# A change to a kernel

A Trainium2 kernel in raw Bass. Each change is traced through the code before it is run; then its result is given, and at the end why.

## The inputs

From the reference program:

~~~python
kernel_name = 'mk_macaron_d1_jaxref_r4_e17090'
_drawn_inputs = setup_inputs
def setup_inputs(seed: int=0):
    np.random.seed(seed)
    _w = jnp.asarray
    def _L0_attn_setup():
        import jax, jax.numpy as jnp
        import numpy as np
        H = 16
        def _alibi_slopes(n):
            start = 2.0 ** (-2.0 ** (-(np.log2(n) - 3)))
            return np.array([start * start ** i for i in range(n)], dtype=np.float32)
        key = jax.random.key(seed)
        ks = jax.random.split(key, 6)
        B, L, C = (2, 512, 256)
        scale = 0.02
        return {'q': jax.random.normal(ks[0], (B, L, C), dtype=jnp.float32), 'Wq': jax.random.normal(ks[1], (C, C), dtype=jnp.float32) * scale, 'Wk': jax.random.normal(ks[2], (C, C), dtype=jnp.float32) * scale, 'Wv': jax.random.normal(ks[3], (C, C), dtype=jnp.float32) * scale, 'Wo': jax.random.normal(ks[4], (C, C), dtype=jnp.float32) * scale, 'bo': jax.random.normal(ks[5], (C,), dtype=jnp.float32) * scale}
    _L0_attn_in = _L0_attn_setup()
    def _L0_ffn_setup():
        import jax, jax.numpy as jnp
        import numpy as np
        DIM = 256
        HIDDEN = 768
        SCALE = 1.0 / 127.0
        def _dequant(w_int, dtype):
            return w_int.astype(dtype) * jnp.asarray(SCALE, dtype)
        key = jax.random.key(seed)
        k_x, k_g, k_u, k_d = jax.random.split(key, 4)
        x = jax.random.normal(k_x, (4, 512, DIM), dtype=jnp.float32)
        w_gate = jax.random.randint(k_g, (HIDDEN, DIM), -127, 128, dtype=jnp.int32)
        w_up = jax.random.randint(k_u, (HIDDEN, DIM), -127, 128, dtype=jnp.int32)
        w_down = jax.random.randint(k_d, (DIM, HIDDEN), -127, 128, dtype=jnp.int32)
        return {'x': x, 'w_gate': w_gate, 'w_up': w_up, 'w_down': w_down}
    _L0_ffn_in = _L0_ffn_setup()
    _d = {'L0_attn_q': _L0_attn_in['q'], 'L0_attn_Wq': _L0_attn_in['Wq'], 'L0_attn_Wk': _L0_attn_in['Wk'], 'L0_attn_Wv': _L0_attn_in['Wv'], 'L0_attn_Wo': _L0_attn_in['Wo'], 'L0_attn_bo': _L0_attn_in['bo'], 'L0_ffn_w_gate': _L0_ffn_in['w_gate'], 'L0_ffn_w_up': _L0_ffn_in['w_up'], 'L0_ffn_w_down': _L0_ffn_in['w_down']}
    _x0 = _d['L0_attn_q']
    _d['L0_attn_q'] = jax.random.normal(jax.random.fold_in(jax.random.key(seed), 1), (8, 512, 256), dtype=_x0.dtype)
    del _x0
    return _d
def setup_inputs(seed=0):
    import zlib
    import numpy as np
    out = dict(_drawn_inputs(seed))
    spreads = {}
    factors = {'L0_attn_Wq': 35.652,
     'L0_attn_Wk': 35.332,
     'L0_attn_Wv': 34.73,
     'L0_attn_Wo': 34.803,
     'L0_attn_bo': 64.0}
    for name, (base, spread) in spreads.items():
        noise = np.random.default_rng([zlib.crc32(name.encode()), seed]).standard_normal(out[name].shape)
        drawn = base * np.exp(spread * noise) if base else spread * noise
        out[name] = jnp.asarray(drawn.astype(out[name].dtype))
    for name, factor in factors.items():
        out[name] = (out[name] * factor).astype(out[name].dtype)
    return out
~~~

## The kernel

This version passes the check below. Parts that the changes do not touch are left out, as marked.

~~~python
from contextlib import ExitStack
import numpy as np
import concourse.bass as bass
from concourse import mybir
F32 = mybir.dt.float32
F32R = mybir.dt.float32r
I32 = mybir.dt.int32
ALU = mybir.AluOpType
ACT = mybir.ActivationFunctionType
P = 128
B, L, C = 8, 512, 256
H, D = 16, 16
FF = 768
TT = L // P
KC = C // P
FT = FF // P
QH = 4
NQ = H // QH
STEPS = 2 * TT
LEAD = 12
SEG = 64
NSEG = L // SEG
ROW_BIAS = 4 * D
ROW_MAX = ROW_BIAS + 4 * NSEG
ROWS = ROW_MAX + 2
DEQ = float(np.float32(1.0 / 127.0))
EXACT = 4096.0
EPS = 1e-5
MAGIC = float(0x5F3759DF)
NEWTON = 3
LINKS = 3 + 3 * NEWTON
LN_OPS = TT + TT + LINKS
def slopes():
    start = 2.0 ** (-2.0 ** (-(np.log2(H) - 3)))
    return np.array([start * start ** i for i in range(H)], dtype=np.float32)
def hi_lo(a):
    a = np.asarray(a, np.float32)
    u = a.view(np.uint32)
    hi = ((u + 0x7FF + ((u >> 12) & 1)) & np.uint32(0xFFFFF000)).view(np.float32)
    return hi, a - hi
# ... lines 41 to 60 left out
    return {"q_bias": qb, "k_bias": kb, "diag_table": diag, "eye_table": np.eye(P, dtype=np.float32)}
FILLS = {
    (0, 3): "heads3_prev", (0, 4): "turn1_prev", (0, 5): "max1", (0, 6): "xt0_next", (0, 7): "xt1_next",
    (1, 0): "qk0_next", (1, 1): "qk1_next", (1, 2): "qk2_next", (1, 3): "heads0", (1, 4): "qk3_next",
    (1, 5): "max2", (1, 6): "v0_next", (1, 7): "out0_prev",
    (2, 0): "v1_next", (2, 1): "out1_prev", (2, 3): "heads1", (2, 5): "max3", (2, 6): "turn0",
    (3, 3): "heads2", (3, 5): "max0_next",
}
ALL_FILLS = list(FILLS.values())
FILLS_BEFORE = ["qk0_next", "qk1_next", "qk2_next", "qk3_next", "v0_next", "v1_next", "max0_next"]
FIRST_FILLS = [f for f in ALL_FILLS if not f.endswith("_prev")]
LAST_FILLS = [f for f in ALL_FILLS if not f.endswith("_next") or f.startswith("xt")]
TAIL_FILLS = ["heads3_prev", "turn1_prev", "out0_prev", "out1_prev"]
def fill_no(b, name):
    if isinstance(b, int):
        if b < 0:
            return FILLS_BEFORE.index(name)
        if b == 0:
            return len(FILLS_BEFORE) + FIRST_FILLS.index(name)
        if b >= B - 1:
            until = len(FILLS_BEFORE) + len(FIRST_FILLS) + (B - 2) * len(ALL_FILLS)
            if b == B - 1:
                return until + LAST_FILLS.index(name)
            return until + len(LAST_FILLS) + TAIL_FILLS.index(name)
    return b * len(ALL_FILLS) + (
        len(FILLS_BEFORE) + len(FIRST_FILLS) - len(ALL_FILLS) + ALL_FILLS.index(name))
HI_KINDS = ("xt", "qk", "turn")
def hi_no(b, name):
    def of(fills):
        return [f for f in fills if f.startswith(HI_KINDS)]
    before, firsts, mids, lasts, tails = map(of, (FILLS_BEFORE, FIRST_FILLS, ALL_FILLS, LAST_FILLS, TAIL_FILLS))
    if isinstance(b, int):
        if b < 0:
            return before.index(name)
        if b == 0:
            return len(before) + firsts.index(name)
        if b >= B - 1:
            until = len(before) + len(firsts) + (B - 2) * len(mids)
            return until + (lasts.index(name) if b == B - 1 else len(lasts) + tails.index(name))
    return b * len(mids) + (len(before) + len(firsts) - len(mids) + mids.index(name))
def build_program(nc, d_x, d_wgu, d_wdn, d_watt, d_bo, d_qb, d_kb, d_diag, d_eye, d_out):
    d_parts = nc.dram_tensor("parts_scratch", (2, P, 2 * 2 * L), F32).ap()
    with ExitStack() as ctx:
        def sem(name):
            return ctx.enter_context(nc.semaphore(name))
        cursor = [-(-nc.sbuf_base // 32) * 32]
        def sb(name, shape, dt=F32, at=None):
            size = 4 * int(np.prod(shape[1:]))
            offset = cursor[0] if at is None else at
            if at is None:
                cursor[0] += -(-size // 32) * 32
            assert offset + size <= nc.sbuf_usable_end
            return nc.alloc_sbuf_tensor_at(name, shape, dt, offset=offset)
        def here():
            return cursor[0]
# ... lines 116 to 120 left out
        wqkv = sb("wqkv", [P, 2, KC, 3 * C], F32R)
# ... lines 122 to 125 left out
        q_aug = sb("q_aug", [P, H, L], F32R)
        wgu_i = sb("wgu_i", [P, KC, 2 * FF], I32, at=here())
        wdn_i = sb("wdn_i", [P, FT, C], I32, at=here() + 4 * KC * 2 * FF)
        k_aug = sb("k_aug", [P, H, L], F32R)
        v_aug = sb("v_aug", [P, TT, H, 2 * D])
        xn = sb("xn", [P, TT, C])
        xnt = sb("xnt", [P, 2, KC, L], F32R)
        row_max = sb("row_max", [P, 2, TT, QH])
# ... lines 134 to 153 left out
        heads = sb("heads", [P, TT, C])
        att_t = sb("att_t", [P, 2, KC, L], F32R)
        max_row = sb("max_row", [2 * QH, L], F32R)
        ps = ctx.enter_context(nc.psum_tensor("ps", [P, 8, L], F32))
        scores_at, max_at, pv, misc = 0, 4, ps[:, 6, :], ps[:, 7, :]
# ... lines 159 to 165 left out
        ln_step, xn_ready = sem("ln_step"), sem("xn_ready")
# ... lines 167 to 169 left out
        filled, drained, hi_ready = sem("filled"), sem("drained"), sem("hi_ready")
        s1_done, s1_used = sem("s1_done"), sem("s1_used")
        neg_hi, neg_ready = sem("neg_hi"), sem("neg_ready")
        aug_done = [sem(f"aug_done{n}") for n in range(NQ)]
        parts_out = sem("parts_out")
        max_moved = sem("max_moved")
        st_done, exp_done, fixed = sem("st_done"), sem("exp_done"), sem("fixed")
        pv_done, heads_t_ready, den_ready, v_ready = (sem(n) for n in ("pv_done", "heads_t_ready", "den_ready", "v_ready"))
        block = ctx.enter_context(nc.Block())
        def wait(eng, s, value):
            if not (isinstance(value, int) and value <= 0):
                eng.wait_ge(s, value)
        def turns(eng, body):
            body(0)
            with eng.Fori(1, B - 1) as b:
                body(b)
            body(B - 1)
        def first(b):
            return isinstance(b, int) and b == 0
        def last(b):
            return isinstance(b, int) and b == B - 1
        def fills_of(b):
            return FIRST_FILLS if first(b) else LAST_FILLS if last(b) else ALL_FILLS
        def x_of(b, tile, n=1):
            at = b * (TT * C) + tile * C
            return x_sb[:, bass.ds(at, n * C)]
        def fill_parts(b, name):
            base = name.split("_")[0]
            seq = b + 1 if name.endswith("_next") else b - 1 if name.endswith("_prev") else b
            return seq, base[:-1], int(base[-1])
        @block.sync
        def _(sp):
# ... lines 202 to 211 left out
            def put_parts(half):
                sp.dma_start(d_parts[half], parts[:, half, :, :, :].rearrange("p a b t -> p (a b t)").bitcast(F32)
                             ).then_inc(parts_out, 16)
            def get_rows(quad, count):
                sp.wait_ge(parts_out, 16 * count)
                half = quad // 2
                these = slice(QH * (quad % 2), QH * (quad % 2 + 1))
                for rep in range(2):
                    for part in range(2):
                        for is_k, aug, r in ((0, q_aug, (2 * rep + part) * D), (1, k_aug, (2 * part + rep) * D)):
                            src = d_parts[half].rearrange("(h d) (a b t) -> d h a b t", d=D, a=2, b=2)
                            sp.dma_start(aug[r:r + D, quad * QH:(quad + 1) * QH, :].bitcast(F32),
                                         src[:, these, is_k, part, :]).then_inc(aug_done[quad], 16)
            def move_max(quad, made):
                sp.wait_ge(drained, made + 1)
                for part in range(2):
                    sp.dma_start(q_aug[ROW_MAX + part:ROW_MAX + part + 1, quad * QH:(quad + 1) * QH, :].bitcast(F32),
                                 max_row[part * QH:(part + 1) * QH, :].bitcast(F32)).then_inc(max_moved, 16)
            for half in range(2):
                sp.wait_ge(drained, fill_no(-1, f"qk{2 * half + 1}_next") + 1)
                put_parts(half)
                for quad in (2 * half, 2 * half + 1):
                    get_rows(quad, half + 1)
            move_max(0, fill_no(-1, "max0_next"))
            def turn(b):
                for n in range(NQ):
                    if n + 1 < NQ:
                        move_max(n + 1, fill_no(b, f"max{n + 1}"))
                    elif not last(b):
                        move_max(0, fill_no(b, "max0_next"))
                    if not last(b):
                        steps = STEPS + 4 if n == 0 else (n + 1) * STEPS
                        sp.wait_ge(st_done, b * (NQ * STEPS) + steps)
                        if n < 2:
                            put_parts(n)
                        get_rows(n, 2 * b + (3 if n == 0 else 4))
            turns(sp, turn)
            def store(b):
                sp.wait_ge(ffn[1]["y_used"], 2 * b + 2)
                sp.dma_start(d_out[b], x_of(b, 0, TT)).then_inc(stored, 16)
            for b in range(B):
                store(b)
            sp.wait_ge(stored, 16 * B)
        @block.gpsimd
        def _(pool):
            pool.wait_ge(w_seen, 3)
            nc.gpsimd.partition_all_reduce(w_top[:, :], w_max[:, 2:3], P, bass.bass_isa.ReduceOp.max).then_inc(w_reduced, 1)
            pool.wait_ge(w_ready, 2)
            pool.wait_ge(watt_ready, 1)
            pool.dma_start(q_aug[ROW_BIAS:ROW_MAX, :, :], d_qb).then_inc(aug_in, 16)
            pool.dma_start(k_aug[ROW_BIAS:ROWS, :, :],
                           d_kb.rearrange("r (o t) -> r o t", o=1).to_broadcast([ROWS - ROW_BIAS, H, L])
# ... lines 264 to 266 left out
            def split_hidden(w, b):
                s = ffn[w]
                for f in range(FT):
                    pool.wait_ge(s["hid_hi"], FT * b + f + 1)
                    nc.gpsimd.tensor_tensor(hid_r[:, 1, f, :], hid[:, f % 2, :], hid_r[:, 0, f, :].bitcast(F32),
                                            ALU.subtract).then_inc(s["hid_lo"], 1)
            turns(pool, lambda b: split_hidden(0, b))
            def place_v(b, quad):
                nc.gpsimd.tensor_copy(
                    v_aug[:, :, quad * QH:(quad + 1) * QH, 0:D],
                    v_new[:, :, quad * QH * D:(quad + 1) * QH * D].rearrange("p t (g d) -> p t g d", g=QH),
                ).then_inc(v_ready, 1)
            pool.wait_ge(drained, fill_no(-1, "v1_next") + 1)
            for quad in range(3):
                place_v(0, quad)
            pool.wait_ge(att_in, 16 * 2)
            def add_bo(b):
                pool.wait_ge(xn_ready, TT * (B + b) + TT)
                for tile in range(TT):
                    nc.gpsimd.tensor_tensor(x_of(b, tile), x_of(b, tile), bo[:], ALU.add).then_inc(bo_added, 1)
            add_bo(0)
            def turn(b):
                for n in range(NQ):
                    for s in range(STEPS):
                        kt, pair = s // 2, s % 2
                        g = b * (NQ * STEPS) + n * STEPS + s
                        if (n, s) == (0, 3) and not first(b):
                            pool.wait_ge(pv_done, b * (NQ * TT))
                        if (n, s) == (2, 4) and not last(b):
                            pool.wait_ge(pv_done, b * (NQ * TT) + 2 * TT)
                            pool.wait_ge(drained, fill_no(b, "v1_next") + 1)
                        if (n, s) == (3, 4) and not last(b):
                            pool.wait_ge(pv_done, b * (NQ * TT) + 3 * TT)
                        pool.wait_ge(exp_done, g + 1)
                        tile = probs[:, kt % 2, 2 * pair:2 * pair + 2, kt * P:(kt + 1) * P]
                        nc.gpsimd.tensor_tensor(tile, tile, diag[:, n * QH + 2 * pair:n * QH + 2 * pair + 2, :],
                                                ALU.mult).then_inc(fixed, 1)
                        if (n, s) == (0, 3):
                            place_v(b, 3)
                        if not last(b):
                            if (n, s) == (1, 0):
                                add_bo(b + 1)
                            if (n, s) == (2, 4):
                                place_v(b + 1, 0)
                                place_v(b + 1, 1)
                            if (n, s) == (3, 4):
                                place_v(b + 1, 2)
# ... lines 314 to 316 left out
        def _(act):
            def ffn_turn(w, b):
                s = ffn[w]
                def hidden_hi(f):
                    act.wait_ge(s["hid_ready"], FT * b + f + 1)
                    if f == 0:
                        wait(act, s["y_done"], 2 * b)
                    nc.scalar.copy(hid_r[:, 0, f, :], hid[:, f % 2, :]).then_inc(s["hid_hi"], 1)
                for f in range(FT):
                    act.wait_ge(s["gate_done"], FT * b + f + 1)
                    wait(act, s["hid_ready"], FT * b + f - 1)
                    nc.scalar.activation(gated[:, f % 2, :], ps[:, gate_at + f % 2, :], ACT.Silu, scale=DEQ
                                         ).then_inc(s["gated_ready"], 1)
                    if f >= 1:
                        hidden_hi(f - 1)
                hidden_hi(FT - 1)
                if not (w == 1 and last(b)):
                    turned(w, b + 1)
            def turned(w, b):
                s = ffn[w]
                for k in range(KC):
                    act.wait_ge(s["turned"], 2 * b + k + 1 - 2 * w)
                    nc.scalar.copy(xnt[:, 0, k, :], ps[:, turn_at + k, :]).then_inc(s["xnt_hi"], 1)
# ... lines 340 to 346 left out
            def drain(b, name):
                at = fill_no(b, name)
                seq, kind, part = fill_parts(b, name)
                if kind in ("heads", "out"):
                    return
                act.wait_ge(filled, at + 1)
                if kind == "xt":
                    nc.scalar.copy(xnt[:, 0, part, :], misc).then_inc(hi_ready, 1)
                elif kind == "qk":
                    half, is_k = part // 2, part % 2
                    if not (isinstance(seq, int) and seq == 0):
                        act.wait_ge(parts_out, 16 * 2 * seq)
                    nc.scalar.activation(parts[:, half, is_k, 0, :], misc, ACT.Copy,
                                         scale=1.0 if is_k else D ** -0.5).then_inc(hi_ready, 1)
                elif kind == "v":
                    if not (isinstance(seq, int) and seq == 0):
                        act.wait_ge(v_ready, NQ * seq)
                    nc.scalar.copy(v_new[:, 2 * part:2 * part + 2, :], misc_tiles).then_inc(drained, 1)
                elif kind == "max":
                    quad_no = seq * NQ + part
                    wait(act, max_moved, quad_no * (16 * 2))
                    nc.scalar.copy(max_row[:, :], misc[0:2 * QH, :]).then_inc(drained, 1)
                elif kind == "turn":
                    nc.scalar.copy(att_t[:, 0, part, :], misc).then_inc(hi_ready, 1)
            for name in FILLS_BEFORE:
                drain(-1, name)
            def take_heads(quad_no):
                act.wait_ge(pv_done, (quad_no + 1) * TT)
                nc.scalar.copy(heads_t[:, :], pv).then_inc(heads_t_ready, 1)
            def turn(b):
                for n in range(NQ):
                    for s in range(STEPS):
                        kt, pair = s // 2, s % 2
                        quad_no = b * NQ + n
                        g = quad_no * STEPS + s
                        act.wait_ge(st_done, g + 1)
                        wait(act, pv_done, quad_no * TT + kt - 1)
                        at = scores_at + 2 * pair
                        nc.scalar.activation(probs[:, kt % 2, 2 * pair:2 * pair + 2, :], ps[:, at:at + 2, :],
                                             ACT.Exp).then_inc(exp_done, 1)
                        if s == 2 and not (first(b) and n == 0):
                            take_heads(quad_no - 1)
                        name = FILLS.get((n, s))
                        if name in fills_of(b):
                            drain(b, name)
# ... lines 392 to 397 left out
        def _(dve):
            def ln_stats(no, b, tile):
                nc.vector.bn_stats(stats[:, tile, :], x_of(b, tile)).then_inc(ln_step, 1)
            def ln_gather(no, b):
                for tile in range(TT):
                    nc.vector.bn_aggr(mean_var[:, tile, :], stats[:, tile, :]).then_inc(ln_step, 1)
            def ln_links(no, which):
                for link in which:
                    dve.wait_ge(ln_step, no * LN_OPS + 2 * TT + link)
                    if link == 0:
                        ins = nc.vector.tensor_scalar(var[:, :], mean_var[:, :, 1], EPS, None, ALU.add)
                    elif link == 1:
                        ins = nc.vector.tensor_scalar(rstd[:, :].bitcast(I32), var[:, :].bitcast(I32), 1, None,
                                                      ALU.logical_shift_right)
                    elif link == 2:
                        ins = nc.vector.tensor_scalar(rstd[:, :].bitcast(I32), rstd[:, :].bitcast(I32), -1.0, MAGIC,
                                                      ALU.mult, ALU.add)
                    elif link % 3 == 0:
                        ins = nc.vector.scalar_tensor_tensor(newton[:, :], rstd[:, :], -0.5, rstd[:, :],
                                                             ALU.mult, ALU.mult)
                    elif link % 3 == 1:
                        ins = nc.vector.tensor_tensor(newton[:, :], newton[:, :], var[:, :], ALU.mult)
                    else:
                        ins = nc.vector.scalar_tensor_tensor(rstd[:, :], newton[:, :], 1.5, rstd[:, :],
                                                             ALU.add, ALU.mult)
                    ins.then_inc(ln_step, 1)
            def ln_apply(no, b, tiles):
                for tile in tiles:
                    dve.wait_ge(ln_step, (no + 1) * LN_OPS)
                    nc.vector.tensor_scalar(xn[:, tile, :], x_of(b, tile), mean_var[:, tile, 0:1],
                                            rstd[:, tile:tile + 1], ALU.subtract, ALU.mult).then_inc(xn_ready, 1)
            def ln_finish(no, b):
                ln_gather(no, b)
                ln_links(no, range(LINKS))
                ln_apply(no, b, range(TT))
            def stats_ready(no):
                dve.wait_ge(ln_step, no * LN_OPS + TT)
            def turned(w, b):
                s = ffn[w]
                for k in range(KC):
                    dve.wait_ge(s["xnt_hi"], 2 * b + k + 1 - 2 * w)
                    nc.vector.tensor_tensor(xnt[:, 1, k, :], ps[:, turn_at + k, :], xnt[:, 0, k, :].bitcast(F32),
                                            ALU.subtract).then_inc(s["xnt_ready"], 1)
            def ffn_turn(w, b):
                s = ffn[w]
                then = (2 * w * B + b + 1, b + 1) if not last(b) else (B, 0) if w == 0 else None
                for f in range(FT):
                    dve.wait_ge(s["gated_ready"], FT * b + f + 1)
                    dve.wait_ge(s["up_done"], FT * b + f + 1)
                    wait(dve, s["hid_lo"], FT * b + f - 1)
                    if then and f == 3:
                        stats_ready(then[0])
                        wait(dve, s["turned"], 2 * b + 2 - 2 * w)
                    nc.vector.scalar_tensor_tensor(hid[:, f % 2, :], ps[:, up_at + f % 2, :], DEQ, gated[:, f % 2, :],
                                                   ALU.mult, ALU.mult).then_inc(s["hid_ready"], 1)
                    if then and f == 2:
                        if last(b):
                            dve.wait_ge(s["y_used"], 2)
                        for tile in range(TT):
                            ln_stats(*then, tile)
                    if then and f == 3:
                        ln_finish(*then)
                if not (w == 1 and last(b)):
                    turned(w, b + 1)
                for j in range(2):
                    dve.wait_ge(s["y_done"], 2 * b + j + 1)
                    nc.vector.scalar_tensor_tensor(x_of(b, 2 * j, 2), ps[:, y_at + j, :], 0.5 * DEQ, x_of(b, 2 * j, 2),
                                                   ALU.mult, ALU.add).then_inc(s["y_used"], 1)
# ... lines 466 to 480 left out
            dve.wait_ge(w_reduced, 1)
            nc.vector.tensor_scalar(beyond[:, :], w_top[:, :], EXACT, None, ALU.is_gt).then_inc(beyond_ready, 1)
            dve.wait_ge(beyond_ready, 1)
            with dve.If(dve.value_load(beyond[0:1, 0:1], min_val=0, max_val=1) != 0):
                dve.wait_ge(w_ready, 2)
                nc.vector.tensor_copy(wgu[:], wgu_i[:]).then_inc(w_general, 1)
                nc.vector.tensor_copy(wdn[:], wdn_i[:]).then_inc(w_general, 1)
            dve.wait_ge(watt_hi, 2)
            nc.vector.tensor_tensor(wqkv[:, 1, :, :], w_att[:, :, 0:3 * C], wqkv[:, 0, :, :].bitcast(F32),
# ... lines 490 to 493 left out
                dve.wait_ge(x_in[b], 16)
            turns(dve, lambda b: ffn_turn(0, b))
            dve.wait_ge(ffn[0]["y_used"], 2 * B)
            def row_maximum(unit, i):
                u = unit[1]
                dve.wait_ge(s1_done, unit[0] + i + 1)
                nc.vector.reduce_max(row_max[:, unit[2], 2 * (u % 2) + i, u // 2:u // 2 + 1],
                                     ps[:, max_at + i, :], mybir.AxisListType.X).then_inc(s1_used, 1)
            def unit_at(b, local):
                return 2 * (b * (NQ * STEPS) + local), local % STEPS, (local // STEPS) % 2
            def negate(quad_no, slot):
                dve.wait_ge(s1_used, (quad_no + 1) * (2 * STEPS))
                m = row_max[:, slot, :, :]
                nc.vector.tensor_scalar(max_in[:, :, 0:QH].bitcast(F32R), m, -1.0, None, ALU.mult).then_inc(neg_hi, 1)
                dve.wait_ge(neg_hi, quad_no + 1)
                nc.vector.scalar_tensor_tensor(max_in[:, :, QH:2 * QH], m, -1.0, max_in[:, :, 0:QH],
                                               ALU.mult, ALU.subtract).then_inc(neg_ready, 1)
            def drain(b, name):
                at = fill_no(b, name)
                seq, kind, part = fill_parts(b, name)
                if kind in HI_KINDS:
                    dve.wait_ge(hi_ready, hi_no(b, name) + 1)
                if kind in ("xt", "turn"):
                    to = xnt if kind == "xt" else att_t
                    nc.vector.tensor_tensor(to[:, 1, part, :], misc, to[:, 0, part, :].bitcast(F32),
                                            ALU.subtract).then_inc(drained, 1)
                elif kind == "qk":
                    half, is_k = part // 2, part % 2
                    nc.vector.scalar_tensor_tensor(parts[:, half, is_k, 1, :], misc, 1.0 if is_k else D ** -0.5,
                                                   parts[:, half, is_k, 0, :].bitcast(F32),
                                                   ALU.mult, ALU.subtract).then_inc(drained, 1)
                elif kind == "heads":
                    dve.wait_ge(filled, at + 1)
                    got = misc.rearrange("p (t g d) -> p t g d", t=TT, g=QH)
                    nc.vector.reciprocal(den[:, :, :, :], got[:, :, :, D:D + 1]).then_inc(den_ready, 1)
                    dve.wait_ge(den_ready, seq * NQ + part + 1)
                    nc.vector.tensor_tensor(
                        heads[:, :, part * QH * D:(part + 1) * QH * D].rearrange("p t (g d) -> p t g d", g=QH),
                        got[:, :, :, 0:D], den[:, :, :, :].to_broadcast([P, TT, QH, D]), ALU.mult
                    ).then_inc(drained, 1)
                elif kind == "out":
                    dve.wait_ge(filled, at + 1)
                    dve.wait_ge(bo_added, TT * (seq + 1))
                    xs = x_of(seq, 2 * part, 2)
                    nc.vector.tensor_tensor(xs, misc, xs, ALU.add).then_inc(drained, 1)
            for name in FILLS_BEFORE[:-1]:
                drain(-1, name)
            for u in range(LEAD):
                for i in range(2):
                    row_maximum(unit_at(0, u), i)
                if u == STEPS - 1:
                    negate(0, 0)
            def turn(b):
                then = (2 * B, 0) if last(b) else (B + b + 1, b + 1)
                for n in range(NQ):
                    for s in range(STEPS):
                        local = n * STEPS + s
                        ahead = not (last(b) and local + LEAD >= NQ * STEPS)
                        if (n, s) == (0, 0) and last(b):
                            dve.wait_ge(drained, fill_no(1, "out1_prev") + 1)
                        if n == 0 and s < 2:
                            ln_stats(*then, 2 * s)
                        if (n, s) == (0, 2):
                            stats_ready(then[0])
                        if ahead:
                            row_maximum(unit_at(b, local + LEAD), 0)
                        if n == 0 and s < 2:
                            ln_stats(*then, 2 * s + 1)
                        if (n, s) == (0, 2):
                            ln_gather(*then)
                        elif n == 0 and 2 < s < 6:
                            ln_links(then[0], (4 * s - 12, 4 * s - 11))
                        if ahead:
                            row_maximum(unit_at(b, local + LEAD), 1)
                        if n == 0 and 2 < s < 6:
                            ln_links(then[0], (4 * s - 10, 4 * s - 9))
                        if (n, s) == (0, 5):
                            ln_apply(*then, range(TT))
                        if s == 4 and not (last(b) and n == NQ - 1):
                            negate(b * NQ + n + 1, (n + 1) % 2)
                        name = FILLS.get((n, s))
                        if name in fills_of(b):
                            drain(b, name)
            turns(dve, turn)
            for name in TAIL_FILLS:
                drain(B, name)
            dve.wait_ge(drained, fill_no(B, TAIL_FILLS[-1]) + 1)
            turns(dve, lambda b: ffn_turn(1, b))
        @block.tensor
        def _(pe):
            def matmul(out, lhs, rhs, start, stop, **k):
                return nc.tensor.matmul(out, lhs, rhs, start=start, stop=stop, **k)
            def turn_x(w, b):
                s = ffn[w]
                pe.wait_ge(xn_ready, TT * (2 * w * B + b + 1))
                if w == 1:
                    wait(pe, s["xnt_ready"], 2 * b - 2)
                else:
                    wait(pe, s["xnt_ready"], 2 * b)
# ... lines 593 to 597 left out
            def ffn_turn(w, b):
                s = ffn[w]
                if w == 0:
                    pe.wait_ge(s["xnt_ready"], 2 * b + 2)
                else:
                    wait(pe, s["xnt_ready"], 2 * b)
                either(lambda weights, r: gate_up(weights[0], r, s, b))
                if not (w == 1 and last(b)):
                    turn_x(w, b + 1)
                wait(pe, s["y_used"], 2 * b)
                either(lambda weights, r: down(weights[1], r, s, b))
            def either(products):
                with pe.If(general != 0):
                    pe.wait_ge(w_general, 2)
                    products((wgu, wdn), F32)
                with pe.Else():
                    products((wgu_r, wdn_r), F32R)
# ... lines 615 to 626 left out
            def down(weights, dtype, s, b):
                for f in range(FT):
                    for part in range(2):
                        pe.wait_ge(s["hid_lo" if part else "hid_hi"], FT * b + f + 1)
                        for t in range(TT):
                            out = ps[:, y_at + t // 2, (t % 2) * C:(t % 2 + 1) * C]
# ... lines 633 to 636 left out
                            if f == FT - 1 and part == 1 and t % 2 == 1:
                                ins.then_inc(s["y_done"], 1)
            pe.wait_ge(eye_in, 16)
            turn_x(0, 0)
            pe.wait_ge(w_ready, 2)
            pe.wait_ge(beyond_ready, 1)
            general = pe.value_load(beyond[0:1, 0:1], min_val=0, max_val=1)
            turns(pe, lambda b: ffn_turn(0, b))
            def split_products(out, lhs, lhs_at, rhs, rhs_at):
                made = [(k, a, c) for k in range(KC) for a, c in ((0, 0), (0, 1), (1, 0))]
                for k, a, c in made:
                    ins = matmul(out, lhs[:, a, k, lhs_at], rhs[:, c, k, rhs_at], (k, a, c) == made[0],
                                 (k, a, c) == made[-1])
                return ins
            def fill(b, name):
                at = fill_no(b, name)
                seq, kind, part = fill_parts(b, name)
                wait(pe, drained, at)
                if kind == "xt":
                    pe.wait_ge(xn_ready, TT * (B + seq + 1))
                    for t in range(TT):
                        ins = nc.tensor.transpose(misc[:, t * P:(t + 1) * P], xn[:, t, part * P:(part + 1) * P], eye[:])
                elif kind == "qk":
                    w0 = (part % 2) * C + (part // 2) * P
                    ins = split_products(misc, wqkv, slice(w0, w0 + P), xnt, slice(0, L))
                elif kind == "v":
                    for t in range(2):
                        tok = (2 * part + t) * P
                        ins = split_products(misc_tiles[:, t, :], xnt, slice(tok, tok + P), wqkv, slice(2 * C, 3 * C))
                elif kind == "max":
                    pe.wait_ge(neg_ready, seq * NQ + part + 1)
                    for t in range(TT):
                        ins = nc.tensor.transpose(misc[0:2 * QH, t * P:(t + 1) * P], max_in[:, t, :], eye[:])
                elif kind == "heads":
                    pe.wait_ge(heads_t_ready, seq * NQ + part + 1)
                    for t in range(TT):
                        ins = nc.tensor.transpose(misc[:, t * P:(t + 1) * P], heads_t[:, t * P:(t + 1) * P], eye[:])
                elif kind == "turn":
                    for t in range(TT):
                        ins = nc.tensor.transpose(misc[:, t * P:(t + 1) * P], heads[:, t, part * P:(part + 1) * P], eye[:])
                elif kind == "out":
                    for t in range(2):
                        tok = (2 * part + t) * P
                        ins = split_products(misc_tiles[:, t, :], att_t, slice(tok, tok + P), wo, slice(0, C))
                ins.then_inc(filled, 1)
            def scores_for_max(b, local, i):
                quad, u = (local // STEPS) % NQ, local % STEPS
                seq = b + local // (NQ * STEPS)
                h = quad * QH + u // 2
                if u == 0 and i == 0:
                    pe.wait_ge(aug_done[quad], (seq + 1) * (16 * 8))
                tile = 2 * (b * (NQ * STEPS) + local) + i
                wait(pe, s1_used, tile - 1)
                t = 2 * (u % 2) + i
                matmul(ps[:, max_at + i, :], q_aug[0:ROW_MAX, h, t * P:(t + 1) * P], k_aug[0:ROW_MAX, h, :],
                       True, True).then_inc(s1_done, 1)
            def weigh_values(quad_no, quad, kt, seq):
                pe.wait_ge(fixed, quad_no * STEPS + 2 * kt + 2)
                if kt == 0:
                    pe.wait_ge(v_ready, seq * NQ + quad + 1)
                    wait(pe, heads_t_ready, quad_no)
                for g in range(QH):
                    ins = matmul(pv[32 * g:32 * g + 32, :], v_aug[:, kt, quad * QH + g, :], probs[:, kt % 2, g, :],
                                 kt == 0, kt == TT - 1, skip_group_check=True)
                ins.then_inc(pv_done, 1)
            pe.wait_ge(ffn[0]["xnt_ready"], 2 * (B + 1))
            pe.wait_ge(ffn[0]["hid_ready"], FT * B)
            pe.wait_ge(ffn[0]["y_used"], 2 * B)
            pe.wait_ge(aug_in, 16 * 2)
            pe.wait_ge(watt_ready, 2)
            for name in FILLS_BEFORE[:-1]:
                fill(-1, name)
            for u in range(LEAD):
                for i in range(2):
                    scores_for_max(0, u, i)
            fill(-1, FILLS_BEFORE[-1])
            def turn(b):
                for n in range(NQ):
                    for s in range(STEPS):
                        kt, pair = s // 2, s % 2
                        quad_no = b * NQ + n
                        g = quad_no * STEPS + s
                        if s == 0:
                            pe.wait_ge(max_moved, (quad_no + 1) * (16 * 2))
                        wait(pe, exp_done, g - 1)
                        for i in range(2):
                            h = n * QH + 2 * pair + i
                            ins = matmul(ps[:, scores_at + 2 * pair + i, :], k_aug[0:ROWS, h, kt * P:(kt + 1) * P],
                                         q_aug[0:ROWS, h, :], True, True)
                        ins.then_inc(st_done, 1)
                        local = n * STEPS + s
                        ahead = not (last(b) and local + LEAD >= NQ * STEPS)
                        if ahead:
                            scores_for_max(b, local + LEAD, 0)
                        if s == 1 and not (first(b) and n == 0):
                            weigh_values(quad_no - 1, (n - 1) % NQ, TT - 1, b)
                        if s in (3, 5, 7):
                            weigh_values(quad_no, n, (s - 3) // 2, b)
                        name = FILLS.get((n, s))
                        if name in fills_of(b):
                            fill(b, name)
                        if ahead:
                            scores_for_max(b, local + LEAD, 1)
            turns(pe, turn)
            weigh_values(B * NQ - 1, NQ - 1, TT - 1, B - 1)
            for name in TAIL_FILLS:
                fill(B, name)
            pe.wait_ge(drained, fill_no(B, TAIL_FILLS[-1]) + 1)
            turns(pe, lambda b: ffn_turn(1, b))
def kernel(**inputs):
    import concourse.bacc as bacc
    from concourse.bass_utils import run_bass_kernel_spmd
    def laid(a):
        return np.ascontiguousarray(a)
# ... lines 751 to 761 left out
    args = [nc.dram_tensor(n, a.shape, mybir.dt.from_np(a.dtype), kind="ExternalInput").ap() for n, a in arrays.items()]
    args.append(nc.dram_tensor("x_out", (B, P, TT * C), F32, kind="ExternalOutput").ap())
# ... lines 764 to 767 left out
~~~

## The check

Each version is built for the chip and then run in the instruction-level simulator with its race detector on. The run must end, and the outputs must be finite and agree with the reference within bounds. A version can fail by a data race, a semaphore race, a deadlock, NaN or inf, wrong values, a read of memory that it has not written, or a refusal by the build. The simulator fills memory that was never written with NaN and refuses most reads of bytes that still belong to an earlier tile.

## Change 1, to the kernel above

~~~diff
--- before.py
+++ after.py
@@ -61,10 +61,10 @@
     return {"q_bias": qb, "k_bias": kb, "diag_table": diag, "eye_table": np.eye(P, dtype=np.float32)}
 FILLS = {
     (0, 3): "heads3_prev", (0, 4): "turn1_prev", (0, 5): "max1", (0, 6): "xt0_next", (0, 7): "xt1_next",
-    (1, 0): "qk0_next", (1, 1): "qk1_next", (1, 2): "qk2_next", (1, 3): "heads0", (1, 4): "qk3_next",
-    (1, 5): "max2", (1, 6): "v0_next", (1, 7): "out0_prev",
-    (2, 0): "v1_next", (2, 1): "out1_prev", (2, 3): "heads1", (2, 5): "max3", (2, 6): "turn0",
-    (3, 3): "heads2", (3, 5): "max0_next",
+    (1, 0): "qk0_next", (1, 1): "qk1_next", (1, 3): "heads0", (1, 4): "qk2_next", (1, 5): "max2",
+    (1, 6): "qk3_next",
+    (2, 0): "out0_prev", (2, 1): "v0_next", (2, 3): "heads1", (2, 5): "max3", (2, 6): "v1_next",
+    (3, 0): "out1_prev", (3, 2): "turn0", (3, 3): "heads2", (3, 5): "max0_next",
 }
 ALL_FILLS = list(FILLS.values())
 FILLS_BEFORE = ["qk0_next", "qk1_next", "qk2_next", "qk3_next", "v0_next", "v1_next", "max0_next"]
@@ -84,6 +84,28 @@
             return until + len(LAST_FILLS) + TAIL_FILLS.index(name)
     return b * len(ALL_FILLS) + (
         len(FILLS_BEFORE) + len(FIRST_FILLS) - len(ALL_FILLS) + ALL_FILLS.index(name))
+WEIGHT_SCORES, WEIGHT_VALUES = 2, 4.4
+WEIGHTS = {"heads": 2, "max": 2, "turn": 2, "xt": 2, "qk": 6, "v": 6, "out": 6}
+MAX_TILES = 2 * NQ * STEPS
+MAX_LEAD = 2 * LEAD
+def spread_tiles():
+    weights = []
+    for n in range(NQ):
+        for s in range(STEPS):
+            half = WEIGHTS[FILLS[n, s].rstrip("_nextprv")[:-1]] / 2 if (n, s) in FILLS else 0
+            weights.append((WEIGHT_SCORES, half, half, WEIGHT_VALUES if s % 2 else 0))
+    whole, done, made, out = sum(map(sum, weights)), 0.0, 0, []
+    for step in weights:
+        counts = []
+        for w in step:
+            done += w
+            until = int(MAX_TILES * done / whole + 1e-6)
+            counts.append(until - made)
+            made = until
+        out.append(counts)
+    assert made == MAX_TILES
+    return out
+TILES_AT = spread_tiles()
 HI_KINDS = ("xt", "qk", "turn")
 def hi_no(b, name):
     def of(fills):
@@ -240,10 +262,10 @@
                     elif not last(b):
                         move_max(0, fill_no(b, "max0_next"))
                     if not last(b):
-                        steps = STEPS + 4 if n == 0 else (n + 1) * STEPS
-                        sp.wait_ge(st_done, b * (NQ * STEPS) + steps)
                         if n < 2:
+                            sp.wait_ge(drained, fill_no(b, f"qk{2 * n + 1}_next") + 1)
                             put_parts(n)
+                        sp.wait_ge(st_done, b * (NQ * STEPS) + (n + 1) * STEPS)
                         get_rows(n, 2 * b + (3 if n == 0 else 4))
             turns(sp, turn)
             def store(b):
@@ -292,7 +314,7 @@
                         g = b * (NQ * STEPS) + n * STEPS + s
                         if (n, s) == (0, 3) and not first(b):
                             pool.wait_ge(pv_done, b * (NQ * TT))
-                        if (n, s) == (2, 4) and not last(b):
+                        if (n, s) == (3, 0) and not last(b):
                             pool.wait_ge(pv_done, b * (NQ * TT) + 2 * TT)
                             pool.wait_ge(drained, fill_no(b, "v1_next") + 1)
                         if (n, s) == (3, 4) and not last(b):
@@ -306,7 +328,7 @@
                         if not last(b):
                             if (n, s) == (1, 0):
                                 add_bo(b + 1)
-                            if (n, s) == (2, 4):
+                            if (n, s) == (3, 0):
                                 place_v(b + 1, 0)
                                 place_v(b + 1, 1)
                             if (n, s) == (3, 4):
@@ -494,13 +516,17 @@
                 dve.wait_ge(x_in[b], 16)
             turns(dve, lambda b: ffn_turn(0, b))
             dve.wait_ge(ffn[0]["y_used"], 2 * B)
-            def row_maximum(unit, i):
-                u = unit[1]
-                dve.wait_ge(s1_done, unit[0] + i + 1)
-                nc.vector.reduce_max(row_max[:, unit[2], 2 * (u % 2) + i, u // 2:u // 2 + 1],
-                                     ps[:, max_at + i, :], mybir.AxisListType.X).then_inc(s1_used, 1)
-            def unit_at(b, local):
-                return 2 * (b * (NQ * STEPS) + local), local % STEPS, (local // STEPS) % 2
+            def row_maxima(b, start, stop):
+                for k in range(start, stop):
+                    tile = k + MAX_LEAD
+                    if last(b) and tile >= MAX_TILES:
+                        return
+                    quad, u = tile // (2 * STEPS), tile % (2 * STEPS)
+                    dve.wait_ge(s1_done, b * MAX_TILES + tile + 1)
+                    nc.vector.reduce_max(row_max[:, quad % 2, u % TT, u // TT:u // TT + 1],
+                                         ps[:, max_at + u % 2, :], mybir.AxisListType.X).then_inc(s1_used, 1)
+                    if u == 2 * STEPS - 1:
+                        negate(b * NQ + quad, quad % 2)
             def negate(quad_no, slot):
                 dve.wait_ge(s1_used, (quad_no + 1) * (2 * STEPS))
                 m = row_max[:, slot, :, :]
@@ -538,39 +564,33 @@
                     nc.vector.tensor_tensor(xs, misc, xs, ALU.add).then_inc(drained, 1)
             for name in FILLS_BEFORE[:-1]:
                 drain(-1, name)
-            for u in range(LEAD):
-                for i in range(2):
-                    row_maximum(unit_at(0, u), i)
-                if u == STEPS - 1:
-                    negate(0, 0)
+            row_maxima(0, -MAX_LEAD, 0)
             def turn(b):
                 then = (2 * B, 0) if last(b) else (B + b + 1, b + 1)
+                made = 0
                 for n in range(NQ):
                     for s in range(STEPS):
                         local = n * STEPS + s
-                        ahead = not (last(b) and local + LEAD >= NQ * STEPS)
                         if (n, s) == (0, 0) and last(b):
                             dve.wait_ge(drained, fill_no(1, "out1_prev") + 1)
                         if n == 0 and s < 2:
                             ln_stats(*then, 2 * s)
                         if (n, s) == (0, 2):
                             stats_ready(then[0])
-                        if ahead:
-                            row_maximum(unit_at(b, local + LEAD), 0)
+                        count = sum(TILES_AT[local])
+                        row_maxima(b, made, made + count // 2)
                         if n == 0 and s < 2:
                             ln_stats(*then, 2 * s + 1)
                         if (n, s) == (0, 2):
                             ln_gather(*then)
                         elif n == 0 and 2 < s < 6:
                             ln_links(then[0], (4 * s - 12, 4 * s - 11))
-                        if ahead:
-                            row_maximum(unit_at(b, local + LEAD), 1)
+                        row_maxima(b, made + count // 2, made + count)
+                        made += count
                         if n == 0 and 2 < s < 6:
                             ln_links(then[0], (4 * s - 10, 4 * s - 9))
                         if (n, s) == (0, 5):
                             ln_apply(*then, range(TT))
-                        if s == 4 and not (last(b) and n == NQ - 1):
-                            negate(b * NQ + n + 1, (n + 1) % 2)
                         name = FILLS.get((n, s))
                         if name in fills_of(b):
                             drain(b, name)
@@ -642,54 +662,62 @@
             pe.wait_ge(beyond_ready, 1)
             general = pe.value_load(beyond[0:1, 0:1], min_val=0, max_val=1)
             turns(pe, lambda b: ffn_turn(0, b))
-            def split_products(out, lhs, lhs_at, rhs, rhs_at):
-                made = [(k, a, c) for k in range(KC) for a, c in ((0, 0), (0, 1), (1, 0))]
-                for k, a, c in made:
-                    ins = matmul(out, lhs[:, a, k, lhs_at], rhs[:, c, k, rhs_at], (k, a, c) == made[0],
-                                 (k, a, c) == made[-1])
+            def split_products(out, lhs, lhs_at, rhs, rhs_at, halves=range(KC)):
+                for k in halves:
+                    for a, c in ((0, 0), (0, 1), (1, 0)):
+                        ins = matmul(out, lhs[:, a, k, lhs_at], rhs[:, c, k, rhs_at], (k, a, c) == (0, 0, 0),
+                                     (k, a, c) == (KC - 1, 1, 0))
                 return ins
-            def fill(b, name):
+            def fill(b, name, halves=(0, 1)):
                 at = fill_no(b, name)
                 seq, kind, part = fill_parts(b, name)
-                wait(pe, drained, at)
+                tiles = [t for half in halves for t in (2 * half, 2 * half + 1)]
+                if halves[0] == 0:
+                    wait(pe, drained, at)
                 if kind == "xt":
-                    pe.wait_ge(xn_ready, TT * (B + seq + 1))
-                    for t in range(TT):
+                    if halves[0] == 0:
+                        pe.wait_ge(xn_ready, TT * (B + seq + 1))
+                    for t in tiles:
                         ins = nc.tensor.transpose(misc[:, t * P:(t + 1) * P], xn[:, t, part * P:(part + 1) * P], eye[:])
                 elif kind == "qk":
                     w0 = (part % 2) * C + (part // 2) * P
-                    ins = split_products(misc, wqkv, slice(w0, w0 + P), xnt, slice(0, L))
+                    ins = split_products(misc, wqkv, slice(w0, w0 + P), xnt, slice(0, L), halves)
                 elif kind == "v":
-                    for t in range(2):
+                    for t in halves:
                         tok = (2 * part + t) * P
                         ins = split_products(misc_tiles[:, t, :], xnt, slice(tok, tok + P), wqkv, slice(2 * C, 3 * C))
                 elif kind == "max":
-                    pe.wait_ge(neg_ready, seq * NQ + part + 1)
-                    for t in range(TT):
+                    if halves[0] == 0:
+                        pe.wait_ge(neg_ready, seq * NQ + part + 1)
+                    for t in tiles:
                         ins = nc.tensor.transpose(misc[0:2 * QH, t * P:(t + 1) * P], max_in[:, t, :], eye[:])
                 elif kind == "heads":
-                    pe.wait_ge(heads_t_ready, seq * NQ + part + 1)
-                    for t in range(TT):
+                    if halves[0] == 0:
+                        pe.wait_ge(heads_t_ready, seq * NQ + part + 1)
+                    for t in tiles:
                         ins = nc.tensor.transpose(misc[:, t * P:(t + 1) * P], heads_t[:, t * P:(t + 1) * P], eye[:])
                 elif kind == "turn":
-                    for t in range(TT):
+                    for t in tiles:
                         ins = nc.tensor.transpose(misc[:, t * P:(t + 1) * P], heads[:, t, part * P:(part + 1) * P], eye[:])
                 elif kind == "out":
-                    for t in range(2):
+                    for t in halves:
                         tok = (2 * part + t) * P
                         ins = split_products(misc_tiles[:, t, :], att_t, slice(tok, tok + P), wo, slice(0, C))
-                ins.then_inc(filled, 1)
-            def scores_for_max(b, local, i):
-                quad, u = (local // STEPS) % NQ, local % STEPS
-                seq = b + local // (NQ * STEPS)
-                h = quad * QH + u // 2
-                if u == 0 and i == 0:
-                    pe.wait_ge(aug_done[quad], (seq + 1) * (16 * 8))
-                tile = 2 * (b * (NQ * STEPS) + local) + i
-                wait(pe, s1_used, tile - 1)
-                t = 2 * (u % 2) + i
-                matmul(ps[:, max_at + i, :], q_aug[0:ROW_MAX, h, t * P:(t + 1) * P], k_aug[0:ROW_MAX, h, :],
-                       True, True).then_inc(s1_done, 1)
+                if halves[-1] == 1:
+                    ins.then_inc(filled, 1)
+            def scores_for_max(b, start, stop):
+                for k in range(start, stop):
+                    tile = k + MAX_LEAD
+                    if last(b) and tile >= MAX_TILES:
+                        return
+                    quad, u = (tile // (2 * STEPS)) % NQ, tile % (2 * STEPS)
+                    seq = b + tile // MAX_TILES
+                    h, t = quad * QH + u // TT, u % TT
+                    if u == 0:
+                        pe.wait_ge(aug_done[quad], (seq + 1) * (16 * 8))
+                    wait(pe, s1_used, b * MAX_TILES + tile - 1)
+                    matmul(ps[:, max_at + u % 2, :], q_aug[0:ROW_MAX, h, t * P:(t + 1) * P], k_aug[0:ROW_MAX, h, :],
+                           True, True).then_inc(s1_done, 1)
             def weigh_values(quad_no, quad, kt, seq):
                 pe.wait_ge(fixed, quad_no * STEPS + 2 * kt + 2)
                 if kt == 0:
@@ -706,11 +734,10 @@
             pe.wait_ge(watt_ready, 2)
             for name in FILLS_BEFORE[:-1]:
                 fill(-1, name)
-            for u in range(LEAD):
-                for i in range(2):
-                    scores_for_max(0, u, i)
+            scores_for_max(0, -MAX_LEAD, 0)
             fill(-1, FILLS_BEFORE[-1])
             def turn(b):
+                made = 0
                 for n in range(NQ):
                     for s in range(STEPS):
                         kt, pair = s // 2, s % 2
@@ -724,19 +751,16 @@
                             ins = matmul(ps[:, scores_at + 2 * pair + i, :], k_aug[0:ROWS, h, kt * P:(kt + 1) * P],
                                          q_aug[0:ROWS, h, :], True, True)
                         ins.then_inc(st_done, 1)
-                        local = n * STEPS + s
-                        ahead = not (last(b) and local + LEAD >= NQ * STEPS)
-                        if ahead:
-                            scores_for_max(b, local + LEAD, 0)
-                        if s == 1 and not (first(b) and n == 0):
-                            weigh_values(quad_no - 1, (n - 1) % NQ, TT - 1, b)
-                        if s in (3, 5, 7):
-                            weigh_values(quad_no, n, (s - 3) // 2, b)
                         name = FILLS.get((n, s))
-                        if name in fills_of(b):
-                            fill(b, name)
-                        if ahead:
-                            scores_for_max(b, local + LEAD, 1)
+                        for piece, count in enumerate(TILES_AT[n * STEPS + s]):
+                            if piece in (1, 2) and name in fills_of(b):
+                                fill(b, name, (piece - 1,))
+                            elif piece == 3 and s == 1 and not (first(b) and n == 0):
+                                weigh_values(quad_no - 1, (n - 1) % NQ, TT - 1, b)
+                            elif piece == 3 and s in (3, 5, 7):
+                                weigh_values(quad_no, n, (s - 3) // 2, b)
+                            scores_for_max(b, made, made + count)
+                            made += count
             turns(pe, turn)
             weigh_values(B * NQ - 1, NQ - 1, TT - 1, B - 1)
             for name in TAIL_FILLS:
~~~

### Trace

1. Hunks in order.
 - `FILLS` is reordered: qk2 to (1,4), qk3 to (1,6), out0 to (2,0), v0 to (2,1), v1 to (2,6), out1 to (3,0), turn0 to (3,2). `max1` stays at (0,5).
 - New `spread_tiles` gives `TILES_AT`: four counts per step, 64 row-maximum tiles per turn; `MAX_LEAD` is 24.
 - SP: `put_parts(n)` now waits on `drained` of qk1 or qk3, and `get_rows(n)` waits for `st_done` of (n+1)*8.
 - Pool: the wait and `place_v(b + 1, 0..1)` move from (2,4) to (3,0).
 - DVE: `row_maximum`/`unit_at` become `row_maxima`, which calls `negate` itself; the call at `s == 4` goes. Touched: `row_max`, `max_in`, PSUM banks 4 and 5, `s1_done`, `s1_used`, `neg_ready`.
 - PE: `split_products` and `fill` take halves, `scores_for_max` takes a range, and the turn interleaves fill halves, value products and tiles by piece.

2. Weights. `FILLS[n, s].rstrip("_nextprv")[:-1]` turns "heads3_prev" into "heads", "v0_next" into "v" and "max1" into "max", so every lookup in `WEIGHTS` succeeds.
 Scores give 32*2 = 64. Values give 16 odd steps * 4.4 = 70.4. Fills: eight of weight 6 (four qk, two v, two out) are 48, and twelve of weight 2 are 24. The whole is 206.4, so one tile falls due per 3.225 of weight. The last value is int(64 + 1e-6) = 64, or 64 even with a small float error, so `assert made == MAX_TILES` holds.

3. SP: does `put_parts(1)` overwrite `d_parts[1]` while an older `get_rows(3)` still reads it?
 The older reads raise `aug_done[3]`, which PE awaits at tile 48, k = 24. That tile is due at weight 80.6. The first eight steps end at 43.6, (1,3) ends at 74.4, and (1,4) passes 76.4, 79.4, 82.4. So k = 24 comes in piece 2 of (1,4), before qk3 is filled at (1,6). The new wait `fill_no(b, f"qk{2 * n + 1}_next") + 1` therefore follows those reads. For half 0, quad 1 is awaited at tile 16, already in the lead. The DRAM reuse is ordered.

4. SP: does the new wait block a move PE needs first? PE at (1,0) needs `max_moved` for quad 1, and `move_max(n + 1, ...)` precedes the qk1 wait in the same trip. At (2,0) it needs quad 2, whose move precedes the qk3 wait. No cycle there, provided max1 itself gets filled.

5. Pool at (3,0): `place_v(b + 1, 0)` waits for `pv_done` of two quads and for `drained` of v1, filled at (2,6). Value products of quad 1 end at (2,1). Both are issued by PE before it needs `fixed` at (3,1) or later. This closes.

6. PSUM and the DVE maxima. PE uses `max_at + u % 2` after `wait(pe, s1_used, b * MAX_TILES + tile - 1)`, so the tile two back in that bank has been read. `row_maxima` reads the same `u % 2` bank after `s1_done` of tile + 1. Fill halves write `misc`, bank 7; the tiles between them write banks 4 and 5, so neither disturbs the other's accumulation bits. For `split_products`, the start flag is on (0,0,0) and the stop flag on (KC-1,1,0), across the two halves. This is consistent.

7. `negate` placement. It now runs when `u == 2 * STEPS - 1`, that is after tile 15 of a quad. Quad q ends at tile 16q + 15. The lead covers tiles 0 to 23, so quad 0 (tile 15) is negated there and `neg_ready` is 1. Quad 1 ends at tile 31, which is k = 31 - 24 = 7 in turn 0.
 Is k = 7 issued before the fill that needs it?

8. The need: `fill` for "max" runs `pe.wait_ge(neg_ready, seq * NQ + part + 1)` when `halves[0] == 0`. For max1 in turn 0 that is `neg_ready >= 2`. It is called at (0,5), piece 1. In the loop, `fill(b, name, (piece - 1,))` precedes `scores_for_max(b, made, made + count)` of the same piece, so only tiles counted through piece 0 of (0,5) are issued by then.

9. Cumulative weight in turn 0, by hand.
 (0,0): 2.
 (0,1): 4, then 8.4.
 (0,2): 10.4.
 (0,3), heads3: 12.4, 13.4, 14.4, 18.8.
 (0,4), turn1: 20.8, 21.8, 22.8.
 (0,5), max1: 24.8 after piece 0, 25.8 after piece 1.
 At piece 0, 64 * 24.8 / 206.4 = 7.69, so `until` is 7: k = 0 to 6, tiles 24 to 30. At piece 1, 64 * 25.8 / 206.4 = 8.0 (with 1e-6 added, 8), so k = 7 belongs to piece 1, after the fill call.
 The counts stay the same for b = 0 although heads3 and turn1 are not filled there, since `TILES_AT` ignores b. `FIRST_FILLS` does contain max1.

10. Following it. PE stands in `fill(0, "max1", (0,))` at `neg_ready >= 2`, having issued 24 + 7 = 31 tiles, so `s1_done` reaches 31. DVE must reduce tile 31 before negating quad 1, and it waits at `dve.wait_ge(s1_done, b * MAX_TILES + tile + 1)` = 32. Only PE's tile 31 raises `s1_done` to 32, and it lies behind the stalled wait in PE's program order.
 Could another instruction raise `neg_ready`? The only printed increment is the second instruction of `negate`, and its only caller is now `row_maxima`; the removed `s == 4` call also depended on those maxima. Could the transposes be overtaken? The wait is in PE's instruction stream, and the Trainium skill says of TensorE only that weight loads may be pulled ahead, with matmuls kept in program order. So the cycle stands on any schedule.

11. Other max fills. max2 at (1,5) needs k = 23, due at 77.4; piece 0 there is at 84.4. max3 at (2,5) needs k = 39, due at 129, and (2,3) passes it. max0 at (3,5) needs k = 55, due at 180.6, and (3,3) passes it. Only max1 is short, by one tile.

12. Anything earlier? Before (0,5), the prelude's tiles are the same 24 as before. max0 is filled after the lead with `neg_ready` 1, and k = 0 to 6 need only quad 1 rows, tiles 24 to 30, whose `aug_done[1]` was already awaited. `max_in` is rewritten only after tile 31, behind the max0 fill. No race shows on that stretch.

13. Weighing. The partly printed helpers `gate_up` and `down` do not bear on this. The one fault is certain and sits in the first turn: PE waits for the negated maxima of quad 1 while the last tile they need follows that wait. The forecast is a hang in turn 0 at the max1 fill.

Verdict before the run: it deadlocks (chance of passing: 3 in 100).

### Result

The version deadlocked.

~~~text
DeadlockException: Deadlock detected!
simulate(): machine quiescent with 55 timeline(s) still parked — deadlock:
  core 0 I-149: parked on SemWait { wait: SyncWait { sync_type: semaphore, id: 149, ant_name: Some("drained"), wait_mode: sem_ge_imm, wait_value: Some(8), wait_reg: None }, receive_overhead_ns: 0 }
  core 0 I-2159: parked on SemWait { wait: SyncWait { sync_type: semaphore, id: 151, ant_name: Some("s1_done"), wait_mode: sem_ge_imm, wait_value: Some(32), wait_reg: None }, receive_overhead_ns: 7 }
  core 0 I-418: parked on SemWait { wait: SyncWait { sync_type: semaphore, id: 162, ant_name: Some("exp_done"), wait_mode: sem_ge_imm, wait_value: Some(7), wait_reg: None }, receive_overhead_ns: 35 }
[cut]
~~~

## Trying a fix

Step 10 found it: `s1_done` parked at 32 is DVE awaiting tile 31, while PE, its own line cut, stands at max1's `neg_ready` wait. The first tile short is k = 7. One more lead tile makes tile 31 k = 6, issued at (0,4), without reordering `FILLS`.

~~~diff
--- before.py
+++ after.py
@@ -88,5 +88,5 @@
 WEIGHTS = {"heads": 2, "max": 2, "turn": 2, "xt": 2, "qk": 6, "v": 6, "out": 6}
 MAX_TILES = 2 * NQ * STEPS
-MAX_LEAD = 2 * LEAD
+MAX_LEAD = 2 * LEAD + 1
 def spread_tiles():
     weights = []
~~~

By the end of (0,4) seven tiles are issued, k = 0 to 6, so tile 31 precedes the max1 fill. Both engines take banks from `u % 2`, so an odd lead is harmless. Tile 48 becomes k = 23, still before qk3 at (1,6), and the prelude's extra tile uses quad 1 rows already awaited. The max0 fill still precedes tile 31. The risk is a second fault from the moved fills. Chance of passing: 87 in 100.

The patched version passed the check.

The run confirms that one more lead tile ends the deadlock, and that all turns then finish with agreeing outputs; the patched version was not run on a chip. It cures the fault: tile 31 now comes before the max1 wait in TensorE's program order, and no wait is added. The fill table and the spreading stay whole; only the lead grows from 24 tiles to 25. No hunk was tested alone, so none is proven by itself.

## Why change 1 failed

The rule comes from the code: a semaphore wait must not stand ahead, on its own queue, of an instruction that the awaited increment depends on. In the kernel before the change, a `LEAD` of 12 steps at two tiles each put tile 31 at (0,3), ahead of max1 at (0,5). A chip would hang too (not run): the Trainium skill's page on debugging hangs names unsatisfiable waits.

The trace in hindsight. The cause was reached. Steps 8 to 10 decided it, and they hold: the tiles due before the max1 fill, the order inside a piece, and the count issued against the count awaited. The bounds for max2, max3 and max0 in step 11 (77.4, 129, 180.6) also come out as written when recounted. The failing run does not test the later steps and turns that steps 3 to 6 argue about, since it never got there. The patched version, with the same fill table and one more lead tile, reached them and passed. Step 6 takes `misc_tiles`, whose definition is left out, as a view of `misc`, and step 10 speaks only of the printed increments of `neg_ready`; the counts that decide the stall rest on printed lines. Step 13 calls `gate_up` partly printed, but only its call is printed; nothing in the stall depends on it.

To carry over. When work is respread over a queue by a weight table, count at each wait how many items precede it in issue order, piece by piece, and compare with the number the awaited producer needs.
